# A change to a kernel

A Trainium2 kernel in Tile for eight cores. Each change is traced through the code before it is run; then its result is given, and at the end why.

## The inputs

From the reference program:

~~~python
kernel_name = 'mk_xattn_ffn_d1_seqx_r2_2a6144'
~~~

The reference program's inputs, by name, type and shape, before any split over the cores:

~~~text
x: bfloat16 [1, 4096, 512]
ctx_1024: bfloat16 [1, 3202, 512]
L0_xattn_Wk: bfloat16 [512, 512]
L0_xattn_Wv: bfloat16 [512, 512]
L0_xattn_bv: bfloat16 [512]
L0_xattn_Wq: bfloat16 [512, 512]
L0_xattn_bq: bfloat16 [512]
L0_xattn_Wo: bfloat16 [512, 512]
L0_xattn_bo: bfloat16 [512]
L0_ffn_w_router: bfloat16 [512, 16]
L0_ffn_w_fc: bfloat16 [16, 512, 256]
L0_ffn_w_gate: bfloat16 [16, 512, 256]
L0_ffn_w_proj: bfloat16 [16, 256, 512]
~~~

## The kernel

This version passes the check below. Parts that the changes do not touch are left out, as marked.

~~~python
import contextlib
import numpy as np
import concourse.bass as bass
import concourse.tile as tile
from concourse import mybir
import ml_dtypes
from concourse.libnrt import PhysicalAddress, get_dma_mask_from_physical, logical_to_physical_core_id
from concourse.dve_ops import TENSOR_MUL_SAT, TENSOR_SCALAR_MUL_SAT
F32 = mybir.dt.float32
BF = mybir.dt.bfloat16
F16 = mybir.dt.float16
I32 = mybir.dt.int32
U32 = mybir.dt.uint32
AF = mybir.ActivationFunctionType
OP = mybir.AluOpType
GRP = [list(range(8))]
EPS = 1e-5
NK = 3202
BIG = 3.0e38
SCL = float(1.0 / np.sqrt(512.0))
def input_shard_spec():
    return {"x": (None, ("core_a", "core_b", "hbm"), None)}
def allgather(tc, every, mine, pattern):
    with tc.collective(replica_groups=GRP, shared_outs=[every], sems=1) as cc:
        (recv,) = cc.sems
        inc = cc.remote_dma_broadcast_einops(every, mine, remote_sem=recv, repeat=pattern)
        cc.wait_inc(recv, inc, acquire=[every])
def kernel(tc, ins, outs):
    nc = tc.nc
    PE_, ACT_, DVE_, POOL_, SP_ = (mybir.EngineType.PE, mybir.EngineType.Activation, mybir.EngineType.DVE, mybir.EngineType.Pool, mybir.EngineType.SP)
    AX = mybir.AxisListType.X
# ... lines 32 to 42 left out
    own = nc.partition_id()
    es = contextlib.ExitStack()
    with es:
        pers = es.enter_context(tc.sbuf_pool(name="pers", bufs=1))
        kpool = es.enter_context(tc.sbuf_pool(name="kpool", bufs=1, side="right"))
        vstack = contextlib.ExitStack()
        vpool = vstack.enter_context(tc.sbuf_pool(name="vpool", bufs=1, side="right"))
        pst = contextlib.ExitStack()
        psum = pst.enter_context(tc.psum_pool(name="psum", bufs=1))
        def ps_mm():
            return psum.tile([128, 512], F32, name="mm", tag="mm", bufs=3)
        def ps_tp(shape, dt):
            return psum.tile(shape, dt, name="tp", tag="tp", bufs=2)
        def ps_acc():
            return psum.tile([128, 512], F32, name="acc", tag="acc", bufs=1)
        def ps_sm(shape):
            return psum.tile(shape, F32, name="sm", tag="sm", bufs=2)
        flip = [0]
        def act_copy(out, in_):
            nc.scalar.activation(out, in_, AF.Copy)
        def evac(out, in_):
            flip[0] ^= 1
            if flip[0]:
                nc.vector.tensor_copy(out, in_)
            else:
                act_copy(out, in_)
        def p_(shape, dt, name):
            return pers.tile(shape, dt, name=name)
# ... lines 71 to 91 left out
        OH = p_([128, 4, 32], BF, "OH")
# ... lines 93 to 100 left out
        sl = p_([128, 4, 2], F32, "sl")
        offi = p_([1, 4, 11, 4], I32, "offi")
        lbB = p_([128, 32], F32, "lbB")
        n1 = p_([1, 2, 16], F32, "n1")
# ... lines 105 to 108 left out
        K = kpool.tile([128, 8, 5, 402], F16, name="K", offset=0)
        V = vpool.tile([128, 8, 3, 512], F16, name="V")
        Vr = vpool.tile([128, 512], F16, name="Vr")
        Vl = vpool.tile([16, 512], F16, name="Vl")
        with tc.sbuf_pool(name="st", bufs=1) as st:
            def s_(shape, dt, name):
                return st.tile(shape, dt, name=name)
            W = {n: s_([128, 4, 512], BF, "W" + n) for n in "kqvo"}
            def loadw(q, n, d):
                q.dma_start(out=W[n][:], in_=d[:, :].rearrange("(t p) d -> p t d", p=128))
            ctxs = s_([128, 3, 512], BF, "ctxs")
            ctxe = s_([18, 512], BF, "ctxe")
            loadw(nc.scalar, "k", Wk_d)
            nc.sync.dma_start(out=ctxs[:], in_=ctx_d[0, bass.ds(pid * 400, 384), :].rearrange("(t p) d -> p t d", p=128))
            nc.sync.dma_start(out=ctxe[:], in_=ctx_d[0, bass.ds(pid * 400 + 384, 18), :])
            bqv = s_([8, 128], BF, "bqv")
            nc.gpsimd.dma_start(out=bqv[0:4, :], in_=bq_d[:].rearrange("(t p) -> t p", p=128))
# ... lines 126 to 132 left out
            nc.gpsimd.dma_start(out=bo_bc[:], in_=bo_d[:].rearrange("(o d) -> o d", o=1).broadcast_to([128, 512]))
            nc.sync.dma_start(out=pmask[:], in_=pm_d[bass.ds(pid, 1), :].broadcast_to([128, 8]))
            nc.sync.dma_start(out=ltri[:], in_=ltri_d[:, :])
            nc.sync.dma_start(out=dcon[:], in_=dcon_d[:, :])
            nc.sync.dma_start(out=wr[:], in_=wr_d[:, :].rearrange("(t p) e -> p t e", p=128))
            nc.vector.tensor_copy(idh[:], idb[:])
            nc.vector.memset(ones[:], 1.0)
            nc.gpsimd.iota(iota16[:], [[1, 16]], base=0, channel_multiplier=0, allow_small_or_imprecise_dtypes=True)
            nc.gpsimd.iota(iota[:], [[1, 512]], base=0, channel_multiplier=0, allow_small_or_imprecise_dtypes=True)
            nc.gpsimd.iota(iota8[:], [[128, 8]], base=0, channel_multiplier=0, allow_small_or_imprecise_dtypes=True)
            for k in range(2):
                nc.gpsimd.iota(aux[:, :, k, 0], [[128, 4]], base=0, channel_multiplier=1, allow_small_or_imprecise_dtypes=True)
            warm = ps_acc()
            def spin(n, w=128):
                for _ in range(n):
                    nc.tensor.matmul(warm[:, 0:w], ones[:], (ones if w == 128 else iota)[:, 0:w], start=True, stop=True)
            turn = [0]
            def st_tp(dt=BF):
                turn[0] += 1
                if turn[0] % 2:
                    return ps_tp([128, 512], dt)
                return psum.tile([128, 512], dt, name="mm", tag="mm", bufs=3)
            def tr4(dst, src, ev, dt=BF):
                for i in range(4):
                    tp = st_tp(dt)
                    for t in range(4):
                        nc.tensor.transpose(tp[:, t * 128 : (t + 1) * 128], src[:, t, i * 128 : (i + 1) * 128], (idb if dt == BF else idh)[:])
                    ev(dst[:, i, :], tp[:])
            vcopy = nc.vector.tensor_copy
            with tc.manual_schedule(engines={PE_, DVE_, ACT_}):
                spin(36)
                WkT = s_([128, 4, 512], BF, "WkT")
# ... lines 165 to 186 left out
                WvT = s_([128, 4, 512], BF, "WvT")
                tr4(WvT, W["v"], act_copy)
                mineK = s_([128, 5, 402], F16, "mineK")
                def k2(ct):
                    mm = ps_mm()
                    for et in range(4):
                        nc.tensor.matmul(mm[:, 0:402], W["q"][:, et, ct * 128 : (ct + 1) * 128], K1T[:, et, :], start=et == 0, stop=et == 3)
                    evac(mineK[:, ct, :], mm[:, 0:402])
                def bcast(cc, i, out, in_, pat):
                    inc = cc.remote_dma_broadcast_einops(out, in_, remote_sem=cc.sems[i], repeat=pat)
                    cc.wait_inc(cc.sems[i], inc, acquire=[out])
                with tc.collective(replica_groups=GRP, shared_outs=[K[:]], sems=2) as cc:
                    k2(0)
                    k2(1)
                    bcast(cc, 0, K[:, :, 0:2, :].rearrange("p r a k -> p r (a k)"), mineK[:, 0:2, :].rearrange("p a k -> p (a k)"), "R p f -> S p R f")
                    mm = ps_mm()
                    for i in range(4):
                        nc.tensor.matmul(mm[:, 0:402], brep[:, i, :], K1T[:, i, :], start=i == 0, stop=i == 3)
                    act_copy(mineK[:, 4, :], mm[:, 0:402])
                    k2(2)
                    k2(3)
                    bcast(cc, 1, K[:, :, 2:5, :].rearrange("p r a k -> p r (a k)"), mineK[:, 2:5, :].rearrange("p a k -> p (a k)"), "R p f -> S p R f")
                stt = s_([128, 4, 6], F32, "stt")
                mv = s_([128, 4, 2], F32, "mv")
                ve = s_([128, 4], F32, "ve")
                rstd = s_([128, 4], F32, "rstd")
# ... lines 213 to 215 left out
                for t in range(4):
                    nc.vector.bn_aggr(mv[:, t, :], stt[:, t, :])
                nc.vector.tensor_scalar(ve[:], mv[:, :, 1], EPS, None, OP.add)
                nc.gpsimd.tensor_tensor(rstd[:], ve[:], mhalf[:].broadcast_to([128, 4]), OP.pow)
                for t in range(4):
                    nc.gpsimd.tensor_tensor(xb[:, t, :], x_s[:, t, :], bo_bc[:], OP.add)
                V1T = s_([128, 4, 402], F16, "V1T")
                for et in range(4):
# ... lines 224 to 226 left out
                    if et % 2:
                        nc.scalar.activation(V1T[:, et, :], mm[:, 0:402], AF.Identity, bias=bTf[:, 4 + et : 5 + et])
                    else:
                        nc.vector.tensor_scalar(V1T[:, et, :], mm[:, 0:402], bTf[:, 4 + et : 5 + et], None, OP.add)
                WoT = s_([128, 4, 512], BF, "WoT")
                tr4(WoT, W["o"], evac)
                for t in range(4):
                    nc.vector.tensor_scalar(xn[:, t, :], x_s[:, t, :], mv[:, t, 0:1], rstd[:, t : t + 1], OP.subtract, OP.mult)
                mineV = s_([128, 3, 512], F16, "mineV")
                mineE = s_([18, 512], F16, "mineE")
                for t in range(4):
# ... lines 238 to 240 left out
                    for et in range(4):
                        nc.tensor.matmul(mm[0:m, :], V1T[:, et, lo : lo + m], WoT[:, et, :], start=et == 0, stop=et == 3)
                    evac(mineV[:, t, :] if t < 3 else mineE[:], mm[0:m, :])
                with tc.collective(replica_groups=GRP, shared_outs=[V[:], Vr[:], Vl[:]], sems=3) as cc:
                    bcast(cc, 0, V[:].rearrange("p r a k -> p r (a k)"), mineV[:].rearrange("p a k -> p (a k)"), "R p f -> S p R f")
                    bcast(cc, 1, Vr[:], mineE[0:16, :], "R p f -> S (R p) f")
                    bcast(cc, 2, Vl[:], mineE[16:18, :], "R p f -> S (R p) f")
                tr4(qT, xn, evac, F16)
                sm = ps_sm([128, 16])
                for ct in range(4):
                    nc.tensor.matmul(sm[:], ones[:], wr[:, ct, :], start=ct == 0, stop=ct == 3)
                vcopy(csum[:], sm[:])
        ews = es.enter_context(tc.sbuf_pool(name="ew", bufs=1))
        wg = ews.tile([128, 16, 4, 256], BF, name="wg", offset=0)
        wf1 = ews.tile([128, 8, 4, 256], BF, name="wf1", offset=32768)
        for e in range(0, 16, 4):
            nc.sync.dma_start(out=wg[:, e : e + 4, :, :], in_=wg_d[e : e + 4, :, :].rearrange("e (t p) h -> p e t h", p=128))
            if e < 8:
                nc.sync.dma_start(out=wf1[:, e : e + 4, :, :], in_=wf_d[e : e + 4, :, :].rearrange("e (t p) h -> p e t h", p=128))
        gas = es.enter_context(tc.sbuf_pool(name="ga", bufs=1))
        S = gas.tile([128, 8, 512], F16, name="S")
        Sd = gas.tile([128, 4, 512], F16, name="Sd")
        XgF = gas.tile([128, 8192], BF, name="Xg")
        Xg = [XgF[:, g * 3072 : g * 3072 + 3072].rearrange("p (c n) -> p c n", c=4) for g in range(2)]
        at_stack = contextlib.ExitStack()
        at = at_stack.enter_context(tc.sbuf_pool(name="at", bufs=1, side="right"))
        def t_(shape, dt, name, bufs=1):
            return at.tile(shape, dt, name=name, tag=name, bufs=bufs)
        st_ = [dict() for _ in range(4)]
        def S_init(t):
            st_[t]["srow"] = t_([128, NK], F32, "srow", 2)
            st_[t]["mx"] = t_([128, 8], F32, "mx", 2)
        def S_chunk(t, R):
            srow, mx = st_[t]["srow"], st_[t]["mx"]
            w = 402 if R == 7 else 400
            mm = ps_mm()
            for ct in range(4):
                nc.tensor.matmul(mm[:, 0:w], qT[:, ct, t * 128 : (t + 1) * 128], K[:, R, ct, 0:w], start=ct == 0, stop=ct == 3)
            nc.vector.tensor_tensor_reduce(srow[:, R * 400 : R * 400 + w], mm[:, 0:w], K[:, R, 4, 0:w], 1.0, -3.0e38, OP.add, OP.max, mx[:, R : R + 1])
        def softmax(t):
# ... lines 281 to 285 left out
            P = t_([128, NK], F16, "P", 2)
# ... lines 287 to 296 left out
        def T(t, b):
            bl = st_[t]["bl"][b * 8 : b * 8 + 8]
            tp = ps_tp([128, 8, 128], F16)
            PT = t_([128, 8, 128], F16, "PT", 4)
            for j, (pa, _, m) in enumerate(bl):
                nc.tensor.transpose(tp[0:m, j, :], pa, idh[:])
            if b == 3:
                nc.vector.tensor_copy(PT[:, 0, :], tp[:, 0, :])
                nc.vector.tensor_copy(PT[0:16, 1, :], tp[0:16, 1, :])
            else:
                nc.vector.tensor_copy(PT[:], tp[:])
            st_[t]["PT"][b] = PT
        def PV(t, b):
            if b == 0:
                st_[t]["acc"] = ps_acc()
            acc, PT = st_[t]["acc"], st_[t]["PT"][b]
            for j, (_, va, m) in enumerate(st_[t]["bl"][b * 8 : b * 8 + 8]):
                nc.tensor.matmul(acc[:], PT[0:m, j, :], va, start=b == 0 and j == 0, stop=b == 3 and j == 1)
        def post(t):
# ... lines 316 to 319 left out
            xhi = t_([128, 512], F16, "xhi")
            act_copy(xhi[:], x2)
            s6 = t_([128, 6], F32, "s6", 2)
            mv2 = t_([128, 2], F32, "mv2", 2)
# ... lines 324 to 335 left out
        def RT_T(t):
            d = st_[t]
            tp = ps_tp([128, 4, 128], F16)
            for i in range(4):
                nc.tensor.transpose(tp[:, i, :], d["xhi"][:, i * 128 : (i + 1) * 128], idh[:])
            d["xhT"] = t_([128, 4, 128], F16, "xhT")
            nc.vector.tensor_copy(d["xhT"][:], tp[:])
# ... lines 343 to 364 left out
        def RT_R(t):
            d = st_[t]
            rp = ps_sm([128, 32])
            for t2 in range(t):
                nc.tensor.matmul(rp[:], ones[:], OH[:, t2, :], start=t2 == 0, stop=False)
            nc.tensor.matmul(rp[:], ltri[:], OH[:, t, :], start=t == 0, stop=True)
            nc.vector.tensor_copy(rank[:, t, :], rp[:])
            if t < 3:
                RT_P(t)
        def RT_P(t):
            d = st_[t]
            nc.vector.reciprocal(p01[:, t, 0:1], d["z"][:])
            nc.vector.tensor_tensor(p01[:, t, 1:2], d["e2"][:], p01[:, t, 0:1], OP.mult)
        def slots(g):
            c, n, b = cntg[:, g, :], n_g[:, g, :], lbase[:, g, :]
            ts = slice(2 * g, 2 * g + 2)
            v = nc.vector
            v.tensor_tensor(n, c[:, 0:16], c[:, 16:32], OP.add)
            yield
            v.tensor_tensor_scan(inc[:, g, :], n, zero16[:], 0.0, OP.add, OP.add)
            yield
            v.tensor_tensor(b[:, 0:16], inc[:, g, :], n, OP.subtract)
            yield
            v.tensor_tensor(b[:, 16:32], b[:, 0:16], c[:, 0:16], OP.add)
            yield
            if g:
                v.tensor_tensor(lbB[:], b, cntg[:, 0, :], OP.subtract)
                b = lbB[:]
            v.tensor_tensor(sla[:, ts, :], rank[:, ts, :], b.unsqueeze(1).broadcast_to([128, 2, 32]), OP.add)
            yield
            v.tensor_tensor(sla[:, ts, :], sla[:, ts, :], OH[:, ts, :], OP.mult)
            yield
            v.tensor_reduce(sl[:, ts, :].rearrange("p t k -> p (t k)"), sla[:, ts, :].rearrange("p t (k e) -> p (t k) e", k=2), axis=AX, op=OP.add)
            for t in range(2 * g, 2 * g + 2):
                for k in range(2):
                    yield
                    v.tensor_scalar(S[:, t * 2 + k, :], iota[:], sl[:, t, k : k + 1], None, OP.is_equal)
                yield
                v.tensor_tensor(Sd[:, t, :], S[:, t * 2, :], S[:, t * 2 + 1, :], OP.add)
        def disp(acc, ct, t):
            nc.tensor.matmul(acc[:], xh[:, t, ct * 128 : (ct + 1) * 128], Sd[:, t, :], start=t % 2 == 0, stop=t % 2 == 1)
        def table(g):
            def put(j, f, *a):
                f(offi[:, :, j, :], *[x.rearrange("p (q e) -> p q e", e=4) if hasattr(x, "rearrange") else x for x in a])
            lb = lbase[0:1, g, 0:16]
            put(4 - g, nc.vector.tensor_copy, lb)
            nc.vector.tensor_scalar(n1[:, g, :], n_g[0:1, g, :], 1.0, None, OP.max)
            put(5 + g, nc.vector.tensor_copy, n1[:, g, :])
            if g:
                nc.vector.tensor_tensor(n1[:, 0, :], n_g[0:1, 0, :], n_g[0:1, 1, :], OP.add)
                put(7, nc.vector.tensor_scalar, n1[:, 0, :], 1.0, None, OP.max)
                put(8, nc.vector.tensor_scalar, lb, 3072.0, None, OP.add)
                put(0, nc.vector.tensor_tensor, lb, lbase[0:1, 0, 0:16], OP.add)
            else:
                put(1, nc.vector.tensor_copy, n_g[0:1, 0, :])
                put(9, nc.vector.tensor_tensor, n_g[0:1, 0, :], dcon[:], OP.add)
                nc.vector.tensor_scalar(d0f[:], n_g[0:1, 0, :], 0.0, 256.0, OP.is_equal, OP.mult)
                put(2, nc.vector.tensor_copy, d0f[:])
                put(10, nc.vector.scalar_tensor_tensor, d0f[:], 256.0, dcon[:], OP.add, OP.add)
        with tc.manual_schedule(engines={PE_, DVE_, ACT_}):
# ... lines 425 to 428 left out
            for t in range(3):
                S_init(t + 1)
                rt = dict(zip((0, 1, 2), (RT_T, RT_L, RT_R))) if t == 2 else dict(zip((1, 2, 4), (RT_T, RT_L, RT_R)))
                for R in range(8):
                    S_chunk(t + 1, R)
# ... lines 434 to 458 left out
                if t == 2:
                    for ct in range(4):
                        mm = ps_mm()
                        for t2 in range(2):
                            disp(mm, ct, t2)
                        act_copy(Xg[0][:, ct, 0:512], mm[:])
                if t == 2:
                    T(3, 0)
# ... lines 467 to 480 left out
            wp = kpool.tile([128, 16, 2, 512], BF, name="wp", offset=0)
            for e in range(0, 16, 4):
                nc.sync.dma_start(out=wp[:, e : e + 4, :, :], in_=wp_d[e : e + 4, :, :].rearrange("e (t p) h -> p e t h", p=128))
            warm = ps_mm()
            spin(7, 512)
# ... lines 486 to 488 left out
            spin(5, 512)
            cps = ps_sm([128, 32])
            for t in range(2, 4):
                nc.tensor.matmul(cps[:], ones[:], OH[:, t, :], start=t == 2, stop=t == 3)
            nc.vector.tensor_copy(cntg[:, 1, :], cps[:])
            nc.vector.tensor_tensor(cnt[:], cntg[:, 0, :], cntg[:, 1, :], OP.add)
            RT_R(3)
            nc.scalar.activation(tabl[:], mhalf[:], AF.Silu)
            spin(12, 512)
        allgather(tc, allc[:], cnt[:], "R p f -> S p R f")
        pst.close()
        at_stack.close()
        vstack.close()
        mo = es.enter_context(tc.sbuf_pool(name="mo", bufs=1, side="right"))
        def m_(shape, dt, name, bufs=1):
            return mo.tile(shape, dt, name=name, tag=name, bufs=bufs)
        wf2 = m_([128, 8, 4, 256], BF, "wf2")
        for e in range(0, 8, 4):
            nc.sync.dma_start(out=wf2[:, e : e + 4, :, :], in_=wf_d[8 + e : 12 + e, :, :].rearrange("e (t p) h -> p e t h", p=128))
        PwT = S
        OB = m_([128, 8, 128], F16, "OB")
        AB = m_([128, 8, 8, 2], F16, "AB")
        oT = m_([128, 4, 1536], BF, "oT")
        RT = m_([128, 4, 16], BF, "RT")
        coli = m_([1, 16], I32, "coli")
        axs = m_([128, 8, 2], F32, "axs")
        dt2 = m_([128, 4, 2, 16], F32, "dt2")
        D8 = m_([128, 4, 8, 16], BF, "D8")
        D8T = m_([128, 4, 128], BF, "D8T")
        def load(eng, ap, mx):
            _, v = nc.values_load_multi_w_load_instructions(ap, engines=(eng,), min_val=0, max_val=mx, skip_runtime_bounds_check_because="prefix sums of at most 512 pairs a group")
            return v
        pinfo = {}
        def ready(e):
            sr = nc.tensor.shape_register(e)
            nc.tensor.move_shape([sr], [[(1, pn[e]), (1, 1), (1, 1), (1, 1)]])
            pinfo[e] = sr
        with tc.psum_pool(name="psd", bufs=1) as psd:
            dps = [psd.tile([128, 512], F32, name="dp", tag="dp", bufs=6) for ct in range(4)]
            with tc.manual_schedule(engines={PE_, DVE_, ACT_, POOL_}):
                sg = slots(1)
                for _ in range(10):
                    next(sg)
                for ct in range(4):
                    disp(dps[ct], ct, 2)
                for _ in sg:
                    pass
                for ct in range(4):
                    disp(dps[ct], ct, 3)
                table(1)
                RT_P(3)
                pn = load(PE_, offi[0:1, :, 7, :], 512)
                for e in range(8):
                    ready(e)
                act_copy(Xg[1][:, 0, 0:512], dps[0][:])
                nc.vector.tensor_copy(Xg[1][:, 1, 0:512], dps[1][:])
                act_copy(Xg[1][:, 2, 0:512], dps[2][:])
                act_copy(Xg[1][:, 3, 0:512], dps[3][:])
                base = m_([128, 32], F32, "base")
                tmpc = m_([128, 8, 32], F32, "tmpc")
                tot0 = m_([128, 16], F32, "tot0")
                nc.gpsimd.tensor_tensor(tmpc[:], allc[:], pmask[:].unsqueeze(2).broadcast_to([128, 8, 32]), OP.mult)
                tma = m_([128, 4, 16], F32, "tma")
                for n in (4, 2):
                    nc.gpsimd.tensor_tensor(tmpc[:, 0:n, :], tmpc[:, 0:n, :], tmpc[:, n : 2 * n, :], OP.add)
                nc.gpsimd.tensor_tensor(base[:], tmpc[:, 0, :], tmpc[:, 1, :], OP.add)
                nc.gpsimd.tensor_tensor(tma[:], allc[:, 0:4, 0:16], allc[:, 4:8, 0:16], OP.add)
                nc.gpsimd.tensor_tensor(tma[:, 0:2, :], tma[:, 0:2, :], tma[:, 2:4, :], OP.add)
                nc.gpsimd.tensor_tensor(tot0[:], tma[:, 0, :], tma[:, 1, :], OP.add)
                nc.gpsimd.tensor_tensor(base[:, 16:32], base[:, 16:32], tot0[:], OP.add)
                cc_ = [m_([1, 32], F32, "cc%d" % i) for i in range(4)]
                q, b0, b1, vq = [c[:] for c in cc_]
                g_ = nc.gpsimd
                k2 = lambda a: a.rearrange("p (k e) -> p k e", k=2)
                two = lambda a: a.unsqueeze(1).broadcast_to([1, 2, 16])
                g_.tensor_tensor(k2(b0), k2(lbase[0:1, 0, :]), two(lbase[0:1, 1, 0:16]), OP.add)
                g_.tensor_tensor(k2(b1), k2(lbB[0:1, :]), two(inc[0:1, 0, :]), OP.add)
                g_.tensor_tensor(b1, b1, b0, OP.subtract)
                g_.tensor_scalar(q, base[0:1, :], -1.0, 511.0, OP.mult, OP.add)
                g_.tensor_tensor(vq, q, cntg[0:1, 0, :], OP.subtract)
                g_.tensor_scalar(vq, vq, 0.0, None, OP.is_ge)
                g_.tensor_tensor(b1, b1, vq, OP.mult)
                g_.tensor_tensor(b0, b0, b1, OP.add)
                g_.tensor_tensor(b0, b0, q, OP.add)
                g_.tensor_tensor(vq, cnt[0:1, :], q, OP.subtract)
                g_.tensor_scalar(vq, vq, 1.0, None, OP.is_ge)
                g_.tensor_scalar(q, q, 0.0, None, OP.is_ge)
                g_.tensor_tensor(vq, vq, q, OP.mult)
                g_.tensor_scalar(b0, b0, -1535.0, None, OP.add)
                g_.tensor_tensor(b0, b0, vq, OP.mult)
                g_.tensor_tensor(b0[:, 0:16], b0[:, 0:16], b0[:, 16:32], OP.add)
                g_.tensor_scalar(coli[:], b0[:, 0:16], 1535.0, None, OP.add)
                g_.memset(oT[:, :, 1535], 0.0)
                gpa = m_([128, 4, 32], F32, "gpa")
                gp = m_([128, 4, 2], F32, "gp")
# ... lines 584 to 595 left out
                nc.gpsimd.tensor_copy(aux[:, :, :, 1], pk[:])
                nc.gpsimd.tensor_tensor(dt2[:], OH4, pd[:].unsqueeze(3).broadcast_to([128, 4, 2, 16]), OP.mult)
                nc.gpsimd.tensor_tensor(dt2[:, :, 0, :], dt2[:, :, 0, :], dt2[:, :, 1, :], OP.add)
                nc.gpsimd.tensor_copy(D8[:], dt2[:, :, 0, :].unsqueeze(2).broadcast_to([128, 4, 8, 16]))
                oadd = m_([128, 4, 2, 16], F32, "oadd")
                slc = m_([128, 8], F32, "slc")
                row = m_([128, 8], F32, "row")
                ab = m_([128, 8, 8], F16, "ab")
                for t in range(4):
                    b = lbase[:, 1, 0:16] if t < 2 else inc[:, 0, :]
                    nc.gpsimd.tensor_tensor(oadd[:, t, :, :], OH4[:, t, :, :], b.unsqueeze(1).broadcast_to([128, 2, 16]), OP.mult)
                oa = oadd[:].rearrange("p t k e -> p (t k) e")
                for n in (8, 4, 2):
                    nc.gpsimd.tensor_tensor(oa[:, :, 0:n], oa[:, :, 0:n], oa[:, :, n : 2 * n], OP.add)
                nc.gpsimd.tensor_tensor(slc[:], oa[:, :, 0], oa[:, :, 1], OP.add)
                nc.gpsimd.tensor_tensor(slc[:], slc[:], sl[:].rearrange("p t k -> p (t k)"), OP.add)
                ge = m_([128, 8, 8], F32, "ge")
                for j in range(8):
                    nc.gpsimd.tensor_scalar(ge[:, j, :], iota8[:], slc[:, j : j + 1], None, OP.is_le)
                nc.gpsimd.tensor_tensor(ab[:, :, 0:7], ge[:, :, 0:7], ge[:, :, 1:8], OP.subtract)
                nc.gpsimd.tensor_copy(ab[:, :, 7], ge[:, :, 7])
                for n in (4, 2):
                    nc.gpsimd.tensor_tensor(ge[:, :, 0:n], ge[:, :, 0:n], ge[:, :, n : 2 * n], OP.add)
                nc.gpsimd.tensor_tensor(row[:], ge[:, :, 0], ge[:, :, 1], OP.add)
                nc.gpsimd.tensor_scalar(row[:], row[:], -1.0, -128.0, OP.add, OP.mult)
                nc.gpsimd.tensor_tensor(row[:], row[:], slc[:], OP.add)
                for j in range(8):
                    nc.gpsimd.tensor_scalar(OB[:, j, :], iota[:, 0:128], row[:, j : j + 1], None, OP.is_equal)
                for c in range(2):
                    nc.gpsimd.tensor_tensor(AB[:, :, :, c], ab[:], aux[:, :, :, c].rearrange("p t k -> p (t k)").unsqueeze(2).broadcast_to([128, 8, 8]), OP.mult)
                nc.gpsimd.tensor_copy(RT[:, 0, 0:8], AB[:, 7, :, 1])
                nc.gpsimd.tensor_copy(RT[:, 1, 0:8], D8[:, 3, 0, 0:8])
                nc.gpsimd.tensor_copy(RT[:, 2, 0:8], OB[:, 7, 0:8])
        hT = m_([128, 2, 2, 512], BF, "hT")
        hs = m_([128, 4, 512], BF, "hs")
        Xf = m_([128, 8448], BF, "Xe")
        Xe = Xf[:, 0:8192].rearrange("p (a c n) -> p a c n", a=4, c=4)
        with tc.psum_pool(name="psf", bufs=1) as psf:
            DC = [0, 1, 3]
            AC = [e for e in range(16) if e not in DC]
            pgf = psf.tile([128, 4, 512], F32, name="pgf")
            pout = psf.tile([128, 4, 512], F32, name="pout")
            s_xa, s_xd, s_g, s_f, s_sg, s_h, s_p, s_o, s_r, s_w = [tc.alloc_semaphore(n) for n in ("s_xa", "s_xd", "s_g", "s_f", "s_sg", "s_h", "s_p", "s_o", "s_r", "s_w")]
            done = {(s_xa, len(AC)): [XgF], (s_xd, len(DC)): [XgF], (s_g, 16): [Xf, wg], (s_f, 32): [Xf, wf1, wf2], (s_sg, 16): [offi], (s_h, 32): [pgf, hs],
                    (s_p, 32): [hT, wp], (s_o, 32): [pout, oT, offi], (s_r, 16): [RT, oT, coli], (s_w, 1): [pgf, wp]}
            ainfo, dinfo, av, dv = {}, {}, [], []
            ac, en = nc.scalar, nc.vector
            def aready(e):
                if e % 4 == 0:
                    av[:] = load(ACT_, offi[0:1, e // 4, 4:11, :].rearrange("p j e -> p (j e)"), 8192)
                offa, na, nb, nt, offb, db, da = av[e % 4 :: 4]
                sr = [ac.shape_register(e)]
                ac.move_shape(sr, [[(1, nt), (512, 2), (1, 1), (1, 1)]])
                if e in AC:
                    sr += [ac.shape_register(16 + 4 * (e % 4) + j) for j in range(4)]
                    ac.move_shape(sr[1:], [[(1, na), (offa, 2), (768, 4), (1, 1)], [(1, na), (da, 2), (512, 4), (1, 1)], [(1, nb), (offb, 2), (768, 4), (1, 1)], [(1, nb), (db, 2), (512, 4), (1, 1)]])
                ainfo[e] = sr
            def dready(e):
                if e % 4 == 0:
                    dv[:] = load(DVE_, offi[0:1, e // 4, 0:8, :].rearrange("p j e -> p (j e)"), 1024)
                offc, n0, d0, offb, offa, na, nb, nt = dv[e % 4 :: 4]
                why = "prefix sums of at most 512 pairs a group; an expert takes a token once, of 256 tokens a group"
                d0 = nc.s_assert_within(d0, 0, 256, skip_runtime_bounds_check_because=why)
                n0 = nc.s_assert_within(n0, 0, 256, skip_runtime_bounds_check_because=why)
                offa = nc.s_assert_within(offa, 0, 512, skip_runtime_bounds_check_because=why)
                offb = nc.s_assert_within(offb, 0, 512, skip_runtime_bounds_check_because=why)
                sr = [en.shape_register(3 * (e % 6) + j) for j in range(3)]
                en.move_shape(sr, [[(1, nt), (1, 1), (1, 1), (1, 1)], [(1, nt), (512, 2), (1, 1), (1, 1)], [(1, nt), (1536, 2), (1, 1), (1, 1)]])
                if e in DC:
                    sr += [en.shape_register(18 + 4 * (DC.index(e) % 3) + j) for j in range(4)]
                    en.move_shape(sr[3:], [[(1, n), (a, 2), (1, 1), (1, 1)] for n in (na, nb) for a in (512, 768)])
                dinfo[e] = (offa, offb, n0, d0, offc, sr)
            with tc.tile_critical(name="ffn", done=done):
                def up(e, bank, w, sem):
                    sr = pinfo[e]
                    for ht in range(2):
                        if bank and e > 0:
                            nc.tensor.wait_ge(s_h, 2 * e - 1 + ht)
                        for ct in range(4):
                            i = nc.tensor.matmul(pgf[:, bank + ht, :].shape_from_register(sr), w[:, e % 8 if bank else e, ct, ht * 128 : (ht + 1) * 128], Xe[:, 1 + e % 3, ct, :].shape_from_register(sr), start=ct == 0, stop=ct == 3)
                        if bank or ht:
                            i.then_inc(sem, 1)
                def gate(e):
                    if e in DC:
                        nc.tensor.wait_ge(s_xd, DC.index(e) + 1)
                    else:
                        nc.tensor.wait_ge(s_xa, AC.index(e) + 1)
                    if e > 0:
                        nc.tensor.wait_ge(s_sg, e)
                    up(e, 0, wg, s_g)
                def fc(e):
                    up(e, 2, wf1 if e < 8 else wf2, s_f)
                def proj(e):
                    sr = pinfo[e]
                    nc.tensor.wait_ge(s_h, 2 * e + 2)
                    for et in range(4):
                        if e > 0 and et % 2 == 0:
                            nc.tensor.wait_ge(s_o, 2 * e - 1 + et // 2)
                        for ht in range(2):
                            i = nc.tensor.matmul(pout[:, et, :].shape_from_register(sr), wp[:, e, ht, et * 128 : (et + 1) * 128], hT[:, e % 2, ht, :].shape_from_register(sr), start=ht == 0, stop=ht == 1)
                        if et % 2:
                            i.then_inc(s_p, 1)
                gate(0)
                fc(0)
                gate(1)
                for e in range(1, 16):
                    if e < 9:
                        ready(e + 7)
                    fc(e)
                    if e < 15:
                        gate(e + 1)
                    proj(e - 1)
                nc.tensor.wait_ge(s_sg, 16)
                for i in range(12):
                    if i == 2:
                        proj(15)
                    sp = nc.tensor.matmul(pgf[:, 0, 0:128], wp[:, 15, 0, 0:128], wp[:, 15, 1, 0:128], start=True, stop=True)
                sp.then_inc(s_w, 1)
                def acopy(e):
                    sr = ainfo[e]
                    if e > 2:
                        ac.wait_ge(s_xa, AC.index(e))
                    if e > 2:
                        ac.wait_ge(s_f, 2 * e - 4)
                    ac.activation(Xf[:, 0:8192].shape_from_register(sr[2]), XgF[:].shape_from_register(sr[1]), AF.Copy)
                    ac.activation(Xf[:, 256:8448].shape_from_register(sr[4]), XgF[:].shape_from_register(sr[3]), AF.Copy).then_inc(s_xa, 1)
                for e in (0, 2, 1, 3):
                    aready(e)
                    if e == 2:
                        acopy(2)
                for e in range(16):
                    if e + 4 < 16:
                        aready(e + 4)
                    s1 = ainfo[e][0]
                    ac.wait_ge(s_g, e + 1)
                    ac.activation(hs[:, e % 2 * 2 : e % 2 * 2 + 2, :].shape_from_register(s1), pgf[:, 0:2, :].shape_from_register(s1), AF.Silu).then_inc(s_sg, 1)
                    if e + 3 in AC:
                        acopy(e + 3)
                def mv(out, so, in_, si):
                    return en.custom_op(TENSOR_SCALAR_MUL_SAT, out=out.shape_from_register(so), in0=in_.shape_from_register(si), s0=1.0, s1=1.0, imm2=BIG)
                def dcopy(e):
                    offa, offb, na, d0, _, sr = dinfo[e]
                    if e > 2:
                        en.wait_ge(s_f, 2 * e - 4)
                    for k in (0, 2):
                        mv(Xe[:, 1 + e % 3, k : k + 2, bass.ds(d0, 256)], sr[3], Xg[0][:, k : k + 2, bass.ds(offa, 256)], sr[4])
                        i = mv(Xe[:, 1 + e % 3, k : k + 2, bass.ds(na, 256)], sr[5], Xg[1][:, k : k + 2, bass.ds(offb, 256)], sr[6])
                    i.then_inc(s_xd, 1)
                def place(e):
                    offc, sr = dinfo[e][4:]
                    for k in range(2):
                        en.wait_ge(s_p, 2 * e + k + 1)
                        c = slice(2 * k, 2 * k + 2)
                        mv(oT[:, c, bass.ds(offc, 512)], sr[2], pout[:, c, :], sr[1]).then_inc(s_o, 1)
                dready(0)
                dcopy(0)
                dready(1)
                dcopy(1)
                dready(2)
                dready(3)
                for e in range(16):
                    s1 = dinfo[e][5][0]
                    h2 = e % 2 * 2
                    en.wait_ge(s_sg, e + 1)
                    for ht in range(2):
                        en.wait_ge(s_f, 2 * e + ht + 1)
                        en.custom_op(TENSOR_MUL_SAT, out=hT[:, e % 2, ht, :].shape_from_register(s1), in0=hs[:, h2 + ht, :].shape_from_register(s1), in1=pgf[:, 2 + ht, :].shape_from_register(s1), s0=BIG, s1=-BIG).then_inc(s_h, 1)
                    if e + 3 in DC:
                        dcopy(e + 3)
                    if e > 0:
                        place(e - 1)
                    if e + 4 < 16:
                        dready(e + 4)
                place(15)
                _, pc = nc.values_load_multi_w_load_instructions(coli[:], engines=(POOL_,), min_val=0, max_val=1535, skip_runtime_bounds_check_because="a position in the output windows, or the spare column")
                for e in range(16):
                    nc.gpsimd.wait_ge(s_o, 2 * e + 2)
                    nc.gpsimd.tensor_copy(RT[:, :, e : e + 1], oT[:, :, bass.ds(pc[e], 1)]).then_inc(s_r, 1)
        psum3 = es.enter_context(tc.psum_pool(name="psum3", bufs=1))
        eo = XgF[:, 0:4096].rearrange("p (s c) -> p s c", s=8)
        yo = hs
        ally = ews.tile([128, 4, 7, 512], BF, name="ally", offset=0)
        cy = [None] * 4
        def C(t, s):
            if s == 0:
                cy[t] = psum3.tile([128, 512], F32, name="cy", tag="cy", bufs=2)
            nc.tensor.matmul(cy[t][:], PwT[:, s, t * 128 : t * 128 + 128], eo[:, s, :], start=s == 0, stop=False)
        def D(t):
            nc.tensor.matmul(cy[t][:], D8T[:, t, :], Ra[:], start=False, stop=True)
            nc.vector.tensor_tensor(yo[:, t, :], cy[t][:], xb[:, t, :], OP.add)
        Ra = m_([128, 512], BF, "Ra")
        RTa = m_([128, 8, 4, 16], BF, "RTa")
        RTb = m_([128, 4, 8, 16], BF, "RTb")
        allgather(tc, RTa[:], RT[:], "R p t e -> S p R t e")
        with tc.manual_schedule(engines={PE_, DVE_, ACT_}):
            axp = psum3.tile([128, 16], F32, name="m", tag="m", bufs=2)
            for j in range(8):
                nc.tensor.matmul(axp[:], OB[:, j, :], AB[:, j, :, :].rearrange("p a c -> p (a c)"), start=j == 0, stop=j == 7)
            nc.vector.tensor_copy(axs[:], axp[:].rearrange("p (a c) -> p a c", c=2))
            def tp4(s):
                tp = psum3.tile([128, 512], BF, name="tp", tag="tp", bufs=4)
                for et in range(4):
                    nc.tensor.transpose(tp[:, et * 128 : (et + 1) * 128], oT[:, et, s * 128 : s * 128 + 128], idb[:])
                return tp
            def pw(s):
                nc.vector.tensor_scalar(PwT[:, s, :], iota[:], axs[:, s, 0:1], axs[:, s, 1:2], OP.is_equal, OP.mult)
            for s in range(8):
                tp = tp4(s)
                (vcopy if s in (3, 7) else act_copy)(eo[:, s, :], tp[:])
                if s == 6:
                    vcopy(RTb[:], RTa[:].rearrange("p r t e -> p t r e"))
                pw(s)
                if s > 3:
                    C(0, s - 4)
            tpd = psum3.tile([128, 4, 128], BF, name="m", tag="m", bufs=2)
            for t in range(4):
                nc.tensor.transpose(tpd[:, t, :], D8[:, t, :, :].rearrange("p r e -> p (r e)"), idb[:])
            act_copy(D8T[:], tpd[:])
            C(0, 4)
            tpr = psum3.tile([128, 512], BF, name="m", tag="m", bufs=2)
# ... lines 816 to 825 left out
        pieces = [(0, i * 32, 32) for i in range(4)] + [(t, h * 64, 64) for t in range(1, 4) for h in range(2)]
        with tc.collective(replica_groups=GRP, shared_outs=[ally[:]], sems=10) as cc:
            for arm in tc.SwitchCoreId([POOL_], n=128):
                rk = arm.logical % 8
                dst = logical_to_physical_core_id(arm.logical - rk, 0)
                to = PhysicalAddress.from_phys(dst, node_id=arm.pa.node_id)
                mask = get_dma_mask_from_physical(arm.pa.phys, dst)
                if rk == 0:
                    cc.wait_entry_barrier(synchronizes=[])
                else:
                    for i, (t, lo, n) in enumerate(pieces):
                            cc.remote_dma(ally[lo : lo + n, t, rk - 1, :], yo[lo : lo + n, t, :], remote_sem=cc.sems[i], pid=to.pnc, routing_id=to.rid, dma_engine_mask=mask)
            with tc.If(own == 0):
                view = out_d[0, :, :].rearrange("(r t p) f -> t p r f", t=4, p=128)
                for t in range(4):
# ... lines 841 to 847 left out
~~~

## The check

Each version is built for the chip and then run in the instruction-level simulator with its race detector on. The run must end, and the outputs must be finite and agree with the reference within bounds. A version can fail by a data race, a semaphore race, a deadlock, NaN or inf, wrong values, a read of memory that it has not written, or a refusal by the build. The simulator fills memory that was never written with NaN and refuses most reads of bytes that still belong to an earlier tile. Tile gives a tile its slot at its first write; tiles of one tag take their slots in the order in which the code first writes them, while other ready work may be reordered; a deadlock over slots is found when the kernel is built. The race detector takes semaphore waits and drains, with what follows from them, as order. Queue order serves between TensorE's matmuls and transposes, except in the row-tile case below; on another engine it does not order a compute instruction's write after an earlier compute instruction's read, whatever the distance. It also counts as data races, when nothing orders them, two engines on one PSUM bank and 32-partition quadrant, reads included; two matmuls from different row tiles of one tiling mode into one bank and quadrant; and two Pool instructions in which different Q7 cores both read or both write the same 16 partitions, the cores being counted from each operand's start partition. A wait on an engine's compute instruction covers its earlier compute instructions. Most reads of SBUF or PSUM bytes last written under another tensor's name are refused, padding included.

## Change 1, to the kernel above

~~~diff
--- before.py
+++ after.py
@@ -523,27 +523,27 @@
             sr = nc.tensor.shape_register(e)
             nc.tensor.move_shape([sr], [[(1, pn[e]), (1, 1), (1, 1), (1, 1)]])
             pinfo[e] = sr
-        with tc.psum_pool(name="psd", bufs=1) as psd:
-            dps = [psd.tile([128, 512], F32, name="dp", tag="dp", bufs=6) for ct in range(4)]
+        fstack = contextlib.ExitStack()
+        psf = fstack.enter_context(tc.psum_pool(name="psf", bufs=1))
+        pgf = psf.tile([128, 4, 512], F32, name="pgf")
+        pout = psf.tile([128, 4, 512], F32, name="pout")
+        if True:
             with tc.manual_schedule(engines={PE_, DVE_, ACT_, POOL_}):
                 sg = slots(1)
-                for _ in range(10):
+                for i in range(10):
                     next(sg)
+                    if i == 4:
+                        RT_P(3)
                 for ct in range(4):
-                    disp(dps[ct], ct, 2)
+                    disp(pout[:, ct, :], ct, 2)
                 for _ in sg:
                     pass
                 for ct in range(4):
-                    disp(dps[ct], ct, 3)
+                    disp(pout[:, ct, :], ct, 3)
                 table(1)
-                RT_P(3)
                 pn = load(PE_, offi[0:1, :, 7, :], 512)
                 for e in range(8):
                     ready(e)
-                act_copy(Xg[1][:, 0, 0:512], dps[0][:])
-                nc.vector.tensor_copy(Xg[1][:, 1, 0:512], dps[1][:])
-                act_copy(Xg[1][:, 2, 0:512], dps[2][:])
-                act_copy(Xg[1][:, 3, 0:512], dps[3][:])
                 base = m_([128, 32], F32, "base")
                 tmpc = m_([128, 8, 32], F32, "tmpc")
                 tot0 = m_([128, 16], F32, "tot0")
@@ -630,14 +630,12 @@
         hs = m_([128, 4, 512], BF, "hs")
         Xf = m_([128, 8448], BF, "Xe")
         Xe = Xf[:, 0:8192].rearrange("p (a c n) -> p a c n", a=4, c=4)
-        with tc.psum_pool(name="psf", bufs=1) as psf:
+        if True:
             DC = [0, 1, 3]
             AC = [e for e in range(16) if e not in DC]
-            pgf = psf.tile([128, 4, 512], F32, name="pgf")
-            pout = psf.tile([128, 4, 512], F32, name="pout")
-            s_xa, s_xd, s_g, s_f, s_sg, s_h, s_p, s_o, s_r, s_w = [tc.alloc_semaphore(n) for n in ("s_xa", "s_xd", "s_g", "s_f", "s_sg", "s_h", "s_p", "s_o", "s_r", "s_w")]
+            s_xa, s_xd, s_g, s_f, s_sg, s_h, s_p, s_o, s_r, s_w, s_xg = [tc.alloc_semaphore(n) for n in ("s_xa", "s_xd", "s_g", "s_f", "s_sg", "s_h", "s_p", "s_o", "s_r", "s_w", "s_xg")]
             done = {(s_xa, len(AC)): [XgF], (s_xd, len(DC)): [XgF], (s_g, 16): [Xf, wg], (s_f, 32): [Xf, wf1, wf2], (s_sg, 16): [offi], (s_h, 32): [pgf, hs],
-                    (s_p, 32): [hT, wp], (s_o, 32): [pout, oT, offi], (s_r, 16): [RT, oT, coli], (s_w, 1): [pgf, wp]}
+                    (s_p, 32): [hT, wp], (s_o, 32): [pout, oT, offi], (s_r, 16): [RT, oT, coli], (s_w, 1): [pgf, wp], (s_xg, 4): [XgF, pout]}
             ainfo, dinfo, av, dv = {}, {}, [], []
             ac, en = nc.scalar, nc.vector
             def aready(e):
@@ -706,7 +704,7 @@
                         gate(e + 1)
                     proj(e - 1)
                 nc.tensor.wait_ge(s_sg, 16)
-                for i in range(12):
+                for i in range(10):
                     if i == 2:
                         proj(15)
                     sp = nc.tensor.matmul(pgf[:, 0, 0:128], wp[:, 15, 0, 0:128], wp[:, 15, 1, 0:128], start=True, stop=True)
@@ -719,16 +717,18 @@
                         ac.wait_ge(s_f, 2 * e - 4)
                     ac.activation(Xf[:, 0:8192].shape_from_register(sr[2]), XgF[:].shape_from_register(sr[1]), AF.Copy)
                     ac.activation(Xf[:, 256:8448].shape_from_register(sr[4]), XgF[:].shape_from_register(sr[3]), AF.Copy).then_inc(s_xa, 1)
-                for e in (0, 2, 1, 3):
+                for ct in range(4):
+                    ac.activation(Xg[1][:, ct, 0:512], pout[:, ct, :], AF.Copy).then_inc(s_xg, 1)
+                for e in range(4):
                     aready(e)
-                    if e == 2:
-                        acopy(2)
                 for e in range(16):
                     if e + 4 < 16:
                         aready(e + 4)
                     s1 = ainfo[e][0]
                     ac.wait_ge(s_g, e + 1)
                     ac.activation(hs[:, e % 2 * 2 : e % 2 * 2 + 2, :].shape_from_register(s1), pgf[:, 0:2, :].shape_from_register(s1), AF.Silu).then_inc(s_sg, 1)
+                    if e == 0:
+                        acopy(2)
                     if e + 3 in AC:
                         acopy(e + 3)
                 def mv(out, so, in_, si):
@@ -739,7 +739,14 @@
                         en.wait_ge(s_f, 2 * e - 4)
                     for k in (0, 2):
                         mv(Xe[:, 1 + e % 3, k : k + 2, bass.ds(d0, 256)], sr[3], Xg[0][:, k : k + 2, bass.ds(offa, 256)], sr[4])
-                        i = mv(Xe[:, 1 + e % 3, k : k + 2, bass.ds(na, 256)], sr[5], Xg[1][:, k : k + 2, bass.ds(offb, 256)], sr[6])
+                        to = Xe[:, 1 + e % 3, k : k + 2, bass.ds(na, 256)]
+                        if e < 2:
+                            ob = nc.s_assert_within(offb, 0, 256, skip_runtime_bounds_check_because="an expert takes a token once, of 256 tokens a group")
+                            i = mv(to, sr[5], pout[:, k : k + 2, bass.ds(ob, 256)], sr[5])
+                        else:
+                            if k == 0:
+                                en.wait_ge(s_xg, 4)
+                            i = mv(to, sr[5], Xg[1][:, k : k + 2, bass.ds(offb, 256)], sr[6])
                     i.then_inc(s_xd, 1)
                 def place(e):
                     offc, sr = dinfo[e][4:]
@@ -771,6 +778,7 @@
                 for e in range(16):
                     nc.gpsimd.wait_ge(s_o, 2 * e + 2)
                     nc.gpsimd.tensor_copy(RT[:, :, e : e + 1], oT[:, :, bass.ds(pc[e], 1)]).then_inc(s_r, 1)
+        fstack.close()
         psum3 = es.enter_context(tc.psum_pool(name="psum3", bufs=1))
         eo = XgF[:, 0:4096].rearrange("p (s c) -> p s c", s=8)
         yo = hs
~~~

### Trace

1. The diff, hunk by hunk.
 - Pool psd with its four `dps` tiles goes. psf opens earlier through `fstack`, holding pgf (4 banks) and pout (4 banks).
 - `RT_P(3)` moves into the sixth `next(sg)` trip, i == 4 being the fifth.
 - `disp` targets `pout[:, ct, :]`. The four evacuations into `Xg[1]` are removed there.
 - New semaphore `s_xg`, with done entry `(s_xg, 4): [XgF, pout]`.
 - The spin count falls from 12 to 10.
 - ACT in the critical section: four copies `pout[:, ct, :]` to `Xg[1]`, each incrementing `s_xg`. `acopy(2)` moves behind the first Silu.
 - DVE `dcopy`: for e < 2 group 1 is read from pout. Otherwise there is a wait `s_xg >= 4`, then `Xg[1]`.
 - `fstack.close()` before psum3.

 Correction to the second line: i == 4 is the fifth trip, so `RT_P(3)` follows the fifth `next(sg)`.

2. PSUM space. `[128, 4, 512]` F32 is 8 KiB per partition, so four banks, and two such tiles fill the eight. `pst.close()` precedes the new pool and `fstack.close()` precedes psum3, so at no point is a ninth bank asked for.

3. RT_P(3). It writes `p01[:, 3, 0:1]` and `p01[:, 3, 1:2]` from `d["z"]` and `d["e2"]`. The lines that make those are left out (RT_L), and they belong to the earlier block. The move only brings the same DVE operations forward, and Tile tracks p01. Nothing is lost.

4. disp into pout. For t = 2, `start=t % 2 == 0` is true, and for t = 3 `stop` is true. Each ct has its own bank, so one `first_mm` cannot clear another group's bits; the Trainium skill's PSUM page limits that clear to one bank and its quadrants. `acc[:]` on an access pattern is an ordinary slice. Rows 0 to 511 of all four banks are written under the name pout before any reader, so no unwritten bytes are read from there.

5. Legality of the new DVE operand. `mv(to, sr[5], pout[:, k : k + 2, bass.ds(ob, 256)], sr[5])` has one tensor input, in PSUM, and an SBUF output. The registers run over `n in (na, nb)` and `a in (512, 768)`: sr[3] = (na, 512), sr[4] = (na, 768), sr[5] = (nb, 512), sr[6] = (nb, 768). pout's ct step is 512 fp32 and Xe's is 512, so sr[5] serves both sides. The bound on ob: expert 0 has offset 0, and expert 1 has at most 256 entries before it, so ob + 256 <= 512 stays inside the bank. The values are right too: `disp` put the same 512 columns in pout that used to go to `Xg[1]`.

6. Who else is on pout when those reads run? ACT's critical stream now starts with
`ac.activation(Xg[1][:, ct, 0:512], pout[:, ct, :], AF.Copy).then_inc(s_xg, 1)` for ct = 0..3, with no wait in front. DVE's starts with `dready(0)`, `dcopy(0)`, `dready(1)`, `dcopy(1)`.
 - e = 0, k = 0: the first `mv` reads Xg[0]; the second reads pout banks ct 0 and 1 from column 0.
 - e = 0, k = 2: pout banks ct 2 and 3.
 - e = 1: the same four banks again, at ob.

 ACT reads ct 0, 1, 2, 3 over all 128 partitions in the same period. Is there any wait between them? `en.wait_ge(s_xg, 4)` stands in the `else` branch, met only for e >= 2, that is `dcopy(3)`. `if e > 2: en.wait_ge(s_f, ...)` is skipped for 0 and 1. On the ACT side the first wait in program order is `ac.wait_ge(s_g, e + 1)`, after the four copies. `dready` and `aready` only load registers from offi on their own engines. Neither engine's reads are therefore ordered with the other's, in either direction.

 Could a common start order them? The critical section's entry can only order both behind the earlier matmuls that wrote pout; it puts no edge between ACT and DVE. The Trainium skill's PSUM page counts reads against reads by ScalarE and VectorE on one bank and quadrant as a collision, and the check names that pair a data race. Four banks, all quadrants, e = 0 and e = 1: the pair is unordered on every schedule.

7. ACT reading its own writes. `acopy(2)` reads `XgF[:]`, including group 1 at 3072 and beyond, which the four copies wrote. Between them stand the register loads, `ac.wait_ge(s_g, 1)` and Silu(0). s_g reaches 1 through gate(0), which waits `s_xd >= 1`, an increment from dcopy(0); that does not wait on s_xg. So no semaphore from the copies reaches `acopy(2)`. In the older text Tile ordered those copies before the critical section; the removed block took that order with it. By the check's wording, waits and drains give order, so this is a second candidate of the same kind, though the ScalarE texts do not settle whether in-order reading after a write suffices. It does not have to be decided here.

8. PE's rewriting of pout. proj(0) waits `s_h >= 2`. Those increments come from DVE after `dcopy(0)` and `dcopy(1)`, and after `en.wait_ge(s_sg, 1)`, which is an ACT increment behind the four copies. A wait on an engine's compute instruction covers its earlier compute instructions, so both readers of pout finish before proj(0) overwrites it.

9. Counts and progress. s_xg receives four increments, equal to the done value 4 and to the wait in dcopy(3). gate(2) wants `s_xa >= 1`, given by acopy(2) after Silu(0), which needs only gate(0). gate(1) wants `s_xd >= 2` and `s_sg >= 1`, both available. acopy(4) comes in trip e = 1, with s_f >= 4 from fc(1), which wants s_h 1 and 2 from DVE trip 0. DVE trip 0 calls dcopy(3), wanting s_f >= 2 and s_xg >= 4. No cycle appears, and the last trips (proj(15) at i = 2, sp at i = 9) are unchanged in shape; `sp.then_inc(s_w, 1)` still gives 1.

10. Weighing. Space, shapes, bounds and the semaphore counts hold, and PE is kept off pout until its readers are through. The fault met first is in step 6: ACT's copies out of pout and DVE's direct reads for experts 0 and 1 share banks and quadrants with no wait between. Step 7 is a possible second fault of the same class. The forecast is a report from the race detector of ACT against DVE on pout, a PSUM bank conflict, before any value could be compared.

Verdict before the run: it fails with a data race (chance of passing: 4 in 100).

### Result

The version failed with a data race.

~~~text
concourse.bass_interp.WorkerRaceCondition: Worker process crashed during simulation: 1 (exit code 1), 2 (exit code 1), 3 (exit code 1), 4 (exit code 1), 5 (exit code 1), 6 (exit code 1), 7 (exit code 1), 8 (exit code 1)
Worker 1 raised bass_rust.PsumBankConflict: PSUM bank conflict (core 0): DVE READ(pout_1363) and the earlier Activation READ(pout_1363) both use PSUM bank 4, partitions 0-31, and nothing orders them: the earlier instruction is Activation instruction #46 and engine DVE is only synchronized with Activation instructions through #44. Two engines may not access one 2048-byte PSUM bank within the same 32-partition quadrant at the same time, reads included and whether or not their bytes overlap (here partitions 0-127 on Activation and 0-127 on DVE): the bank is one single-ported RAM per partition and [cut]
Prior Instruction I-2079 : ACT Activation wait:S[PE_88]>=614 out=[dt.bfloat16@Xg_530_set+3072:[[8192, 128], [1, 512]]] in=[dt.float32@pout_1363_set:[[2048, 128], [1, 512]], 0, 1, 0] func=ActivationFunctionType.Copy  update:S[s_xg]++1 layer=timed_kernel
Current Instruction I-2732 : DVE TENSOR_SCALAR_MUL_SAT wait:S[PE_88]>=614 out=[dt.bfloat16@Xe_1550_set:R[DVE_tmp_6233][[8448, 128], [512, 2], [1, 256]]$shape20] in=[dt.float32@pout_1363_set:R[DVE_tmp_6237][[2048, 128], [512, 2], [1, 256]]$shape20, 1, 1] isa_opcode=174 verify=True op_name=TENSOR_SCALAR_MUL_SAT rd1_en=False subdim=0 shape=CustomDveShape.TTSS imm2=3e+38 row=2 perf_max=0 stateful=False  layer=timed_kernel
Prior Instruction Traceback:
File "kernel.py", line 721, in kernel
ac.activation(Xg[1][:, ct, 0:512], pout[:, ct, :], AF.Copy)
~~~

## Trying a fix

Step 6 found this fault: DVE's I-2732, a direct read of pout in `dcopy`, and ACT's I-2079 share bank 4, and DVE is synchronized with Activation only through #44, not #46; the message is cut after that. `ac.wait_ge(s_xd, 2)` orders ACT's copies last. A wait on `s_xg` closes step 7.

~~~diff
--- before.py
+++ after.py
@@ -718,4 +718,5 @@
                     ac.activation(Xf[:, 0:8192].shape_from_register(sr[2]), XgF[:].shape_from_register(sr[1]), AF.Copy)
                     ac.activation(Xf[:, 256:8448].shape_from_register(sr[4]), XgF[:].shape_from_register(sr[3]), AF.Copy).then_inc(s_xa, 1)
+                ac.wait_ge(s_xd, 2)
                 for ct in range(4):
                     ac.activation(Xg[1][:, ct, 0:512], pout[:, ct, :], AF.Copy).then_inc(s_xg, 1)
@@ -729,4 +730,5 @@
                     ac.activation(hs[:, e % 2 * 2 : e % 2 * 2 + 2, :].shape_from_register(s1), pgf[:, 0:2, :].shape_from_register(s1), AF.Silu).then_inc(s_sg, 1)
                     if e == 0:
+                        ac.wait_ge(s_xg, 4)
                         acopy(2)
                     if e + 3 in AC:
~~~

`dcopy(0)` and `dcopy(1)` give `s_xd` its first two counts without waiting for ACT, so the copies start after every direct read and no cycle arises. The third count comes from `dcopy(3)`, behind `s_xg >= 4`. PE still waits for `s_sg` and `s_h` before `proj(0)`. All totals stay. The remaining risk is a value error or an ordering fault that the early stop hid; the printed code shows none. Chance of passing: 84 in 100.

The patched version passed the check.

The run confirms that the patch cures the conflict on `pout` by real order; the patched version was not run on a chip. It gives up the overlap of ACT's four copies with DVE's reads for experts 0 and 1, and keeps the direct reads. The `ac.wait_ge(s_xg, 4)` before `acopy(2)` was not tested alone, so the run does not show that it was needed.

## Why change 1 failed

The rule that decides is in the check and the message, and the Trainium skill's PSUM page agrees: two engines may not use one bank and quadrant at once, reads included. In the earlier kernel each bank of `dps` had one evacuating engine, and `dcopy` read only `Xg` in SBUF.

A chip is exposed too: the page measured ScalarE reads against VectorE reads as a collision with mostly wrong data. Overlap in time is possible there, since both reads wait for the same PE count.

The trace in hindsight. Steps 5 and 6 hold and decide it. Step 1 first places `RT_P(3)` in the sixth trip and sets that right itself: it follows the fifth `next(sg)`. Step 4's "Rows 0 to 511" are columns, since a bank has 128 partitions; its conclusion stands. Step 3 rests on left-out lines for `d["z"]` and `d["e2"]`. Step 5's use of `sr[5]` on both sides is borne out by `$shape20` on both operands of the DVE instruction: 18 + 0 + 2 for expert 0. Step 7's second candidate, `acopy(2)` reading what ACT's own copies wrote with no wait, is settled by neither run; the patched version has a wait there.

To carry over. When a copy out of PSUM moves into a critical section with hand-written semaphores and another engine starts to read the same banks directly, look for a wait between the two readers, because two reads of one bank and quadrant by different engines also collide.
